# A change to a kernel

A Trainium2 kernel in raw Bass for eight cores. Each change is traced through the code before it is run; then its result is given, and at the end why.

## The inputs

From the reference program:

~~~python
kernel_name = 'mk_audio_tower_d1_tok_audfeat1024_r4_edd173'
~~~

The reference program's inputs, by name, type and shape, before any split over the cores:

~~~text
x: float32 [128, 250, 256]
L0_tok_w: float32 [256, 256]
L0_attn_time_maa_x: float32 [256]
L0_attn_time_maa_wkvrg: float32 [5, 256]
L0_attn_tm_w1: float32 [256, 160]
L0_attn_tm_w2: float32 [5, 32, 256]
L0_attn_time_decay: float32 [256]
L0_attn_td_w1: float32 [256, 64]
L0_attn_td_w2: float32 [64, 256]
L0_attn_time_faaaa: float32 [16, 16]
L0_attn_Wr: float32 [256, 256]
L0_attn_Wk: float32 [256, 256]
L0_attn_Wv: float32 [256, 256]
L0_attn_Wg: float32 [256, 256]
L0_attn_Wo: float32 [256, 256]
L0_attn_ln_w: float32 [256]
L0_attn_ln_b: float32 [256]
L0_ffn_combine_weights: float32 [2048, 8]
L0_ffn_top_idx: int32 [512, 8]
L0_ffn_W1: float32 [8, 256, 1024]
L0_ffn_b1: float32 [8, 1024]
L0_ffn_W2: float32 [8, 1024, 256]
L0_ffn_b2: float32 [8, 256]
~~~

## The kernel

This version passes the check below. Parts that the changes do not touch are left out, as marked.

~~~python
from contextlib import ExitStack
import concourse.bass as bass
from concourse import mybir
F32 = mybir.dt.float32
I32 = mybir.dt.int32
BF16 = mybir.dt.bfloat16
ALU = mybir.AluOpType
ACT = mybir.ActivationFunctionType
AX_X = mybir.AxisListType.X
P = 128
C = 256
NC = C // P
T = 125
B = 128
NCORES = 8
BL = B // NCORES
EPS = 1e-5
SIZES = (4, 4, 4, 4)
NG = len(SIZES)
assert sum(SIZES) == BL
STARTS = tuple(sum(SIZES[:g]) * T for g in range(NG))
GB = max(SIZES)
GT = GB * T
K = 16
HEADS = P // K
LORA = 32
NMIX = 5
DW = 64
UNITS = NC * K
BATCH = 4
BATCHES = UNITS // BATCH
QUAD = 32
VREP_RING, RING, RS_RING = 6, 4, 10
PADS, MADE = 3, 6
E, CAP, FF, NTOK = 8, 512, 1024, 2048
NF = FF // P
TPE = CAP // P
HALVES = 2
NH = NF // HALVES
W_RING = 2 * HALVES
EARLY = 5
MOE = "moe"
MSEQ = -(-NTOK // T)
MFULL = MSEQ // NCORES
MT = MFULL * T + NTOK - (MSEQ - 1) * T
MTILES = -(-MT // P)
PLACES = 104
PASSES = -(-MT // PLACES)
assert PLACES <= P
assert MSEQ == NCORES * MFULL + 1 and MT <= STARTS[NG - 2]
COL = {"maa_x": 0, "maa": NC, "decay": NC * 6, "u": NC * 7, "ln_w": NC * 8, "ln_b": NC * 9}
NPAR = NC * 10
AHEAD_SLOT = {"tok0": 0, "tok1": 1, "mean": 4, "var": 7}
AHEAD_STEP = {"gate": 3, "cent": 5, "xn": 9, "sx": 10, "xxx": 11}
DIFF_STEP = 26
FRONT_SLOT = {"m": 12, "m4": 13, "td": 20, "ww0": 23, "ww1": 23, "v0": 18, "v1": 19, "k0": 21, "k1": 22, "r0": 24, "r1": 25,
              **{f"delta{f}{c}": (17, 16, 15, 20, 23)[f] for f in range(NMIX) for c in range(NC)}}
ADD_TURN = {2: 1, 1: 2, 3: 3, 4: 4}
MIX_PART = {2: 0, 1: 1, 0: 2, 3: 0, 4: 1}
MIX_AFTER = {3: "v1", 4: "k1"}
LOAD_STEP = 10
GATE_SLOT = {"g0": 1, "g1": 2}
RUK_SLOT = {"ruk0": 3, "ruk1": 8}
TABLE_SLOTS = {**{(n, u): name for n in range(NG) for u, name in ((7, "exp"), (12, "tanh"), (22, "exp"), (31, "tanh"))},
               (NG - 1, 4): "gelu", (NG - 1, 8): "exp", (NG - 1, 12): "gelu", (NG - 1, 28): "gelu",
               (NG, 4): "gelu", (NG, 9): "exp", (NG, 11): "gelu", (NG, 27): "exp", (NG, 29): "gelu", (NG + 1, 8): "exp"}
SCAN_SLOT = {"var0": 27}
TAIL_SLOT = {"var1": 9, "out0": 18, "out1": 20}
TAKE_0, TAKE_1 = 23, 7
YLAG = 5
FRONT_BANKS, TAIL_BANKS = 4, 1
NORM_WALK = 2
NORM_SLOT = {"mean": 22, "var": 25, "turn0": 28, "turn1": 29, "turn2": 30}
EXPERT_AT = [(n * UNITS + u) for n, u in ((NG - 1, 4), (NG - 1, 13), (NG - 1, 19), (NG, 4), (NG, 11), (NG, 16), (NG, 21), (NG, 26))]
PICK_LAG, GATHER_LAG, HALF_LAG, OUT_LAG = -4, -2, 2, 4
LISTS_SLOT, SPREAD_SLOT = (3, 6, 8, 10, 13, 15, 18, 20), 0
LOAD_AT = {(1, 3): 0, (1, 13): 1, (1, 23): 2, (3, 1): 3}
SCATTER_SLOT = {6: (0, 1), 10: (2, 3, 4), 14: (5, 6, 7)}
LAST_WALK = NG + 1
def walks():
    def at(g):
        return g if 0 <= g < NG else None
    return [(at(s + 1), at(s + 1), at(s), at(s - 1)) for s in range(-1, NG + 1)]
def due(n, u, lag):
    return [e for e in range(E) if EXPERT_AT[e] + lag == n * UNITS + u]
def pe_uses(kind):
    uses = []
    for n, (ahead, front, scan, tail) in enumerate(walks()):
# ... lines 89 to 103 left out
FRONT_TURN = {(use, g): n for n, (_, _, use, g) in enumerate(pe_uses("front"))}
TAIL_TURN = {(use, g): n for n, (_, _, use, g) in enumerate(pe_uses("tail"))}
def value_of(u):
    return u % BATCH * (K // BATCH) + u % K // BATCH
def lora_rows(f):
    first = f * LORA if f < NMIX - 1 else (f - 1) * LORA
    return slice(first, first + LORA)
def wait(eng, sem, value):
    if value > 0:
        eng.wait_ge(sem, value)
def tower(nc, d):
    with ExitStack() as ctx:
        def sb(name, shape, dt=F32):
            return ctx.enter_context(nc.sbuf_tensor(name, shape, dt))
        def ps(name):
            return ctx.enter_context(nc.psum_tensor(name, [P, 512], F32))
        def sem(name):
            return ctx.enter_context(nc.semaphore(name))
# ... lines 122 to 135 left out
        def ahead_part(first, chunks):
            return ahead_buf[:, first * GT:(first + chunks) * GT].rearrange("p (c n) -> p c n", n=GT)
# ... lines 138 to 143 left out
        xn = sb("xn", [P, NC, GB, T + 1])
# ... lines 145 to 153 left out
        gate = sb("gate", [P, 2, NC, GT])
# ... lines 155 to 160 left out
        y_sq = sb("y_sq", [P, NC, GT])
# ... lines 162 to 182 left out
        o_rows = sb("o_rows", [P, E, C])
        flat_weights = weights[:].rearrange("p s n -> p (s n)")
        same = flat_weights[:, 0:E * TPE * MT // 2].bitcast(BF16).rearrange("p (t n) -> p t n", n=MT)
# ... lines 186 to 190 left out
        W_PART = NC * FF // HALVES
# ... lines 192 to 220 left out
        rows_zeroed = sem("rows_zeroed")
# ... lines 222 to 224 left out
        outputs_padded = sem("outputs_padded")
# ... lines 226 to 247 left out
        xn_ready = sem("xn_ready")
        sx_ready = sem("sx_ready")
        xxx_ready = sem("xxx_ready")
        xf_ready = sem("xf_ready")
        xw_ready = sem("xw_ready")
        decay_ready = sem("decay_ready")
        r_copied = sem("r_copied")
        vrep_loaded = [sem(f"vrep_loaded{n}") for n in range(VREP_RING)]
# ... lines 256 to 264 left out
        yrstd_ready = sem("yrstd_ready")
        yn_ready = sem("yn_ready")
        affine_ready = sem("affine_ready")
        z_ready = sem("z_ready")
        stored = sem("stored")
        x_dram = d["x"].rearrange("a (c p) n -> p (a c) n", p=P)
        out_dram = d["out"].rearrange("(c p) n -> p c n", p=P)
        def place(use, g):
            if (use, g) in FRONT_TURN:
                turn, n = divmod(FRONT_TURN[use, g], FRONT_BANKS)
                return front_bank[n], turn, front_filled[n], front_read[n]
            turn, n = divmod(TAIL_TURN[use, g], TAIL_BANKS)
            return tail_bank[n], turn, tail_filled[n], tail_read[n]
        def bank_of(use, g):
            return place(use, g)[0]
        def read_sem(use, g):
            return place(use, g)[3]
        def free(eng, use, g):
            _, turn, _, read = place(use, g)
            wait(eng, read, turn)
        def filled(eng, use, g):
            _, turn, fill, _ = place(use, g)
            wait(eng, fill, turn + 1)
        def was_read(eng, use, g):
            _, turn, _, read = place(use, g)
            wait(eng, read, turn + 1)
        def cols(g):
            return MT if g == MOE else SIZES[g] * T
        def by_seq(ap):
            return ap.rearrange("p (b t) -> p b t", t=T)
        def moe_cols(g):
            return min(max(MT - STARTS[g], 0), cols(g))
        def stores(count):
            return sum(moe_cols(g) < cols(g) for g in range(max(count, 0)))
        def rows_of(j):
            return min(P, MT - j * P)
        def load_unit(eng, unit):
            e, half = divmod(unit, HALVES)
            for part in range(2):
                eng.dma_start(weights[:, unit % W_RING, part * W_PART:(part + 1) * W_PART],
                              d["W"][e % E, half, :, part * W_PART:(part + 1) * W_PART]) \
                    .then_inc(w_loaded[unit % W_RING], 16)
        def load_lists(eng, e):
            part, at = wide[e % E]
            lists = d["lists"][e % E].rearrange("a n -> (a n)")
            eng.dma_start(part[:, at:at + 2 * MT], lists.unsqueeze(0).to_broadcast([P, 2 * MT])) \
                .then_inc(lists_wide[e % E], 16)
        def if_overflow(engine):
            engine.wait_ge(flag_ready, 1)
            return engine.If(engine.value_load(overflow[0:1, 0:1], min_val=0, max_val=1) > 0)
        block = ctx.enter_context(nc.Block())
        def each_slot(eng_slot):
            for n, stages in enumerate(walks()):
                for u in range(UNITS):
                    eng_slot(n, u, *stages)
        def load_x(eng, g):
            eng.dma_start(x_in[:, :, 0:cols(g)], x_dram[:, :, STARTS[g]:STARTS[g] + cols(g)]).then_inc(x_loaded, 16)
        def load_square(eng, tile, name, done):
            eng.dma_start(tile[:], d[name].rearrange("(c p) n -> p c n", p=P)).then_inc(done, 16)
        SMALL = 1 + NMIX + 2 + 4
        def x_f(f):
            return mixed[:, MIX_PART[f]]
        def make_diff(engine, g):
            engine.tensor_tensor(diff[:, :, 0:cols(g)], x_in[:, 0:NC, 0:cols(g)], x_in[:, NC:2 * NC, 0:cols(g)],
                                 ALU.subtract).then_inc(diff_ready, 1)
        def make_sx(engine, g):
            for c in range(NC):
                last = engine.tensor_tensor(by_seq(sx[:, c, 0:cols(g)]), xn[:, c, 0:SIZES[g], 0:T],
                                            xn[:, c, 0:SIZES[g], 1:T + 1], ALU.subtract)
            last.then_inc(sx_ready, 1)
        @block.sync
        def _(sp):
            load_x(sp, 0)
            sp.dma_start(ids, d["ids"]).then_inc(lists_ready, 16)
            sp.dma_start(idx[:], d["idx"]).then_inc(lists_ready, 16)
            sp.dma_start(own_w, d["own_w"]).then_inc(lists_ready, 16)
            sp.dma_start(ident[:], d["ident"]).then_inc(lists_ready, 16)
            load_square(sp, tm_w1, "tm_w1", small_ready)
            sp.wait_ge(zeroed, PADS)
            for f in range(NMIX):
                sp.dma_start(tm_w2[lora_rows(f), f, :], d["tm_w2"][f * LORA:(f + 1) * LORA, :]).then_inc(small_ready, 16)
            sp.dma_start(td_w1[:, :, 0:DW], d["td_w1"].rearrange("(c p) n -> p c n", p=P)).then_inc(small_ready, 16)
            sp.dma_start(td_w2[0:DW, :], d["td_w2"]).then_inc(small_ready, 16)
            load_square(sp, w_k, "Wk", big_ready)
            load_square(sp, w_r, "Wr", big_ready)
            sp.dma_start(slots[:], d["slots"]).then_inc(biases_ready, 16)
            sp.dma_start(slot_col[:], d["slot_col"]).then_inc(biases_ready, 16)
            sp.dma_start(b1[:], d["b1"].rearrange("p (e n) -> p e n", e=E)).then_inc(biases_ready, 16)
            sp.dma_start(b2[:], d["b2"]).then_inc(biases_ready, 16)
            def spread_values(u, g):
                c, v = u // K, value_of(u)
                if u % K == 0:
                    sp.wait_ge(v_stored[g % 2][c], 16 * (g // 2 + 1))
                wait(sp, kv_ready, g * UNITS + u - VREP_RING + 1)
                rows = d["v_rows"][g % 2, c, v * HEADS:(v + 1) * HEADS, 0:cols(g)]
                at = (g * UNITS + u) % VREP_RING
                sp.dma_start(vrep[:, at, 0:cols(g)], rows.unsqueeze(0).to_broadcast([K, HEADS, cols(g)])) \
                    .then_inc(vrep_loaded[at], 16)
            def slot(n, u, ahead, front, scan, tail):
                if scan is not None:
                    spread_values(u, scan)
                if n == 0 and u == UNITS - 1:
                    sp.wait_ge(pos_ready, 1)
                    for part, source in enumerate((scale8, pos8)):
                        sp.dma_start(d["lists"][:, part, :], source[:]).then_inc(lists_stored, 16)
            each_slot(slot)
            sp.wait_ge(moe_summed, NC)
            sp.dma_start(out_dram[:, :, 0:MT], h_moe[:]).then_inc(moe_stored, 16)
            sp.wait_ge(moe_stored, 16)
        @block.tensor
        def _(pe):
            pe.wait_ge(made, MADE)
            pe.wait_ge(tok_ready, 16)
            def dense(use, g, weights, moving):
                bank, _, fill, _ = place(use, g)
                free(pe, use, g)
                for i in range(NC):
                    last = nc.tensor.matmul(bank[:, 0:cols(g)], weights(i), moving(i)[:, 0:cols(g)],
                                            start=(i == 0), stop=(i == NC - 1))
                last.then_inc(fill, 1)
            def single(use, g, weights, moving):
                bank, _, fill, _ = place(use, g)
                free(pe, use, g)
                nc.tensor.matmul(bank[:, 0:cols(g)], weights, moving[:, 0:cols(g)], start=True, stop=True) \
                    .then_inc(fill, 1)
            def choose_rows():
                pe.wait_ge(picks_made, E + 1)
                for t in range(E * TPE):
                    if t % TPE == 0:
                        pe.wait_ge(same_ready, t // TPE + 1)
                    last = nc.tensor.matmul(y_ps[0:E, 0:MT], row_of[:, t // TPE, :], same[:, t, :],
                                            start=(t == 0), stop=(t == E * TPE - 1))
                last.then_inc(counted, 1)
            def turn_places():
                pe.wait_ge(pos_ready, 1)
                for j in range(MTILES):
                    rows = slice(j * P, j * P + rows_of(j))
                    nc.tensor.transpose(y_ps[0:rows_of(j), j * E:(j + 1) * E], pos8[:, rows], ident[0:E, 0:E])
                at = MTILES * E
                nc.tensor.transpose(y_ps[0:1, at:at + E], most8[:], ident[0:E, 0:E]).then_inc(turned, 1)
# ... lines 405 to 423 left out
            def gather(e):
                pe.wait_ge(pick_ready, e + 1)
                if e == 0:
                    for j in range(MTILES):
                        was_read(pe, f"turn{j}", MOE)
                bank, _, fill, _ = place(f"gather{e}", MOE)
                free(pe, f"gather{e}", MOE)
                for i in range(NC):
                    for j in range(MTILES):
                        last = nc.tensor.matmul(bank[:, i * PLACES:(i + 1) * PLACES], x_rows[:, j, i * P:(i + 1) * P],
                                                pick[:, e % 2, j, :], start=(j == 0), stop=(j == MTILES - 1))
                last.then_inc(fill, 1)
# ... lines 436 to 448 left out
            def second_layer(e):
                bank, _, fill, _ = place(f"o{e}", MOE)
                free(pe, f"o{e}", MOE)
                for n in range(NF):
                    if n % NH == 0:
                        was_read(pe, f"h{n // NH}_{e}", MOE)
                    unit = e * HALVES + n // NH
                    last = nc.tensor.matmul(bank[0:PLACES, 0:C], hid[:, n, :], w2[:, unit % W_RING, n % NH, :],
                                            start=(n == 0), stop=(n == NF - 1))
                last.then_inc(fill, 1)
            def scatter(e):
                if e == 0:
                    pe.wait_ge(biases_ready, 16 * 4)
                    pe.wait_ge(scanned, NG * UNITS)
                    for c in range(NC):
                        nc.tensor.matmul(sum_banks[c][:, 0:MT], b2[:, c * P:(c + 1) * P], scale8[:], start=True,
# ... lines 465 to 471 left out
            def moe_use(use):
                if use in NORM_SLOT:
                    norm_use(use, MOE)
                elif use.startswith("gather"):
                    gather(int(use[6:]))
                elif use.startswith("h"):
                    first_layer(int(use[3:]), int(use[1]))
                else:
                    second_layer(int(use[1:]))
            def front_use(use, g):
# ... lines 482 to 500 left out
                    was_read(pe, "m" if f < NMIX - 1 else "m4", g)
                    single(use, g, tm_w2[:, f, out], m_a if f < NMIX - 1 else m_b)
                elif use == "td":
                    wait(pe, xw_ready, g + 1)
                    dense(use, g, lambda i: td_w1[:, i, :], lambda i: x_f(0)[:, i, :])
                elif use in ("ww0", "ww1"):
                    was_read(pe, "td", g)
                    single(use, g, td_w2[:, out], td_h)
                else:
                    f, weight = {"k": (1, w_k), "v": (2, w_v), "r": (3, w_r), "g": (4, w_g)}[use[0]]
                    wait(pe, xf_ready, g * (NMIX - 1) + ADD_TURN[f])
                    if g == 0:
                        pe.wait_ge(big_ready, 16 * 4)
                        if use[0] == "v":
                            pe.wait_ge(w_v_ready, 1)
                    dense(use, g, lambda i: weight[:, i, out], lambda i: x_f(f)[:, i, :])
            def tail_use(use, g):
                c = int(use[-1])
                if use in ("ruk0", "ruk1"):
                    was_read(pe, f"r{c}", g)
                    single(use, g, head_u[:, c, :], rk[:, c, :])
                elif use in ("var0", "var1"):
                    wait(pe, y_squared, g * NC + c + 1)
                    single(use, g, head_mean[:], y_sq[:, c, :])
                else:
                    wait(pe, z_ready, g * NC + NC)
                    dense(use, g, lambda i: w_o[:, i, c * P:(c + 1) * P], lambda i: y[:, i, :])
            def sum_keys(b, g):
                c, j = divmod(b, K // BATCH)
                wait(pe, rs_ready, g * UNITS + (b + 1) * BATCH)
                if j == 0:
                    wait(pe, y_read, g * NC + c)
                for q in range(BATCH):
                    u = b * BATCH + q
                    last = nc.tensor.matmul(y_ps[q * QUAD:(q + 1) * QUAD, 0:cols(g)], value_sum[:, j, :],
                                            rs[:, (g * UNITS + u) % RS_RING, 0:cols(g)], start=(j == 0),
                                            stop=(j == K // BATCH - 1))
                last.then_inc(y_part, 1)
            uses = [(n, slot, use, g, kind, f) for kind, f in (("front", front_use), ("tail", tail_use))
                    for n, slot, use, g in pe_uses(kind)]
            def slot(n, u, ahead, front, scan, tail):
                if n == 0 and u == AHEAD_SLOT["var"] + 1:
                    choose_rows()
                if n == 0 and u == FRONT_SLOT["m4"] + 1:
                    turn_places()
                b, off = divmod(u - YLAG, BATCH)
                if off == BATCH - 1:
                    if b >= 0 and scan is not None:
                        sum_keys(b, scan)
                    if b < 0 and tail is not None:
                        sum_keys(BATCHES + b, tail)
                for walk, at, use, g, kind, emit in uses:
                    if (walk, at) == (n, u):
                        if g == MOE:
                            moe_use(use)
                        else:
                            emit(use, g)
                if n == LAST_WALK:
                    for e in SCATTER_SLOT.get(u, ()):
                        scatter(e)
# ... lines 561 to 569 left out
        def _(dve):
# ... lines 571 to 578 left out
            nc.vector.memset(state[:, :, 0:1], 0.0).then_inc(made, 1)
            nc.vector.memset(xn[:, :, :, 0:1], 0.0).then_inc(made, 1)
            def set_up():
                dve.wait_ge(small_ready, 16 * SMALL)
                dve.wait_ge(params_ready, 16)
                for c in range(NC):
                    u_col = params[:, COL["u"] + c:COL["u"] + c + 1]
                    nc.vector.tensor_scalar(head_u[:, c, :], head_to_value[:], u_col, None, ALU.mult)
                nc.vector.tensor_scalar(head_mean[:], head_mean[:], 1.0 / K, None, ALU.mult)
                by_head = w_v[:].rearrange("p i (o v h) -> p (i o) h v", o=NC, h=HEADS)
                nc.vector.tensor_reduce(w_v_sum[:], by_head, AX_X, ALU.add).then_inc(w_v_summed, 1)
                dve.wait_ge(w_v_summed, 1)
                for n in range(NC * NC):
                    total = w_v_sum[:, n].unsqueeze(2).to_broadcast([P, HEADS, K])
                    last = nc.vector.scalar_tensor_tensor(by_head[:, n], total, -1.0 / K, by_head[:, n], ALU.mult,
                                                          ALU.add)
                last.then_inc(w_v_ready, 1)
            def compare_lists(first, last_expert):
                if first == 0:
                    dve.wait_ge(lists_ready, 16 * 4)
                    nc.vector.tensor_copy(idx_f[:], idx[:]).then_inc(count_step, 1)
                    dve.wait_ge(count_step, 1)
                for t in range(first * TPE, last_expert * TPE):
                    last = nc.vector.tensor_scalar(same[:, t, :], ids, idx_f[:, t:t + 1], None, ALU.is_equal)
                    if t % TPE == TPE - 1:
                        last.then_inc(same_ready, 1)
            def place_rows():
                dve.wait_ge(counted, 1)
                count = y_ps[0:E, 0:MT]
                nc.vector.memset(o_rows[P - QUAD:, :, :], 0.0).then_inc(outputs_padded, 1)
                nc.vector.memset(ones8, 1.0).then_inc(count_step, 1)
                nc.vector.tensor_tensor(scale8[:], count, own_w, ALU.mult).then_inc(count_step, 1)
                nc.vector.tensor_scalar(present, count, 1.0, None, ALU.min).then_inc(count_step, 1)
                dve.wait_ge(count_step, 4)
                nc.vector.tensor_tensor_scan(places, ones8, present, 0.0, ALU.mult, ALU.add).then_inc(count_step, 1)
                dve.wait_ge(count_step, 5)
                nc.vector.tensor_tensor(places, places, present, ALU.mult).then_inc(count_step, 1)
                dve.wait_ge(count_step, 6)
                nc.vector.tensor_reduce(most8[:], places, AX_X, ALU.max)
                nc.vector.tensor_scalar(pos8[:], places, -1.0, None, ALU.add).then_inc(pos_ready, 1)
            def take_places():
                nc.vector.memset(pos_t[:], -1.0).then_inc(turned_read, 1)
                dve.wait_ge(turned, 1)
                dve.wait_ge(turned_read, 1)
                for j in range(MTILES):
                    rows = rows_of(j)
                    nc.vector.tensor_copy(pos_t[0:rows, j, :], y_ps[0:rows, j * E:(j + 1) * E])
                at = MTILES * E
                nc.vector.tensor_reduce(most[:], y_ps[0:1, at:at + E], AX_X, ALU.max).then_inc(turned_read, 1)
                dve.wait_ge(turned_read, 2)
                nc.vector.tensor_scalar(overflow[:], most[:], float(PLACES), None, ALU.is_gt).then_inc(flag_ready, 1)
            def make_pick(e):
                if e >= 2:
                    filled(dve, f"gather{e - 2}", MOE)
                nc.vector.tensor_tensor(pick[:, e % 2], slots[:, 0:PLACES].unsqueeze(1).to_broadcast([P, MTILES, PLACES]),
                                        pos_t[:, :, e % E:e % E + 1].to_broadcast([P, MTILES, PLACES]),
                                        ALU.is_equal).then_inc(pick_ready, 1)
            def make_spread(e):
                dve.wait_ge(lists_wide[e % E], 16 * (e // E + 1))
                wait(dve, scattered, e - E + 1)
                nc.vector.scalar_tensor_tensor(spread[:, e % E], pos_wide[e % E], slot_col[:],
                                               scale_wide[e % E], ALU.is_equal, ALU.mult) \
                    .then_inc(spread_made, 1)
# ... lines 642 to 656 left out
            def scan_unit(u, g):
                if u == 0:
                    wait(dve, decay_ready, g * NC + NC)
                wait(dve, kv_ready, g * UNITS + u + 1)
                wait(dve, rs_ready, g * UNITS + u + 1 - RING)
                if u % K == 0:
                    w = w_s[:, u // K, 0:SIZES[g]].rearrange("p b t -> p (b t)")
                else:
                    wait(dve, w_placed, g * NC + u // K + 1)
                    w = w_ps[:, 0:cols(g)]
                nc.vector.tensor_tensor_scan(state[:, u % RING, 1:cols(g) + 1], w,
                                             kv[:, 0:cols(g)],
                                             0.0, ALU.mult, ALU.add).then_inc(scanned, 1)
            def take_y(c, g):
                wait(dve, y_part, g * BATCHES + (c + 1) * (K // BATCH))
                if g > 0:
                    filled(dve, "out1", g - 1)
                nc.vector.tensor_tensor(y[:, c, 0:cols(g)], y_ps[:, 0:cols(g)], y_now[:, c, 0:cols(g)],
                                        ALU.add).then_inc(y_read, 1)
            def slot(n, u, ahead, front, scan, tail):
                if n == 0 and u == 0:
# ... lines 678 to 681 left out
                    compare_lists(EARLY, E)
                if n == 0 and u == FRONT_SLOT["m"]:
                    set_up()
                    place_rows()
                if n == 0 and u == FRONT_SLOT["m4"] + 1:
                    take_places()
                if n == NORM_WALK and u == NORM_SLOT["mean"] + 1:
                    filled(dve, "mean", MOE)
# ... lines 690 to 706 left out
                    scan_unit(u, scan)
                if scan is not None:
                    for c in range(NC):
                        if u == RUK_SLOT[f"ruk{c}"] + 1:
                            use = f"ruk{c}"
                            filled(dve, use, scan)
                            was_read(dve, f"v{c}", scan)
                            wait(dve, y_read, (scan - 1) * NC + c + 1)
                            nc.vector.tensor_tensor(y_now[:, c, 0:cols(scan)], bank_of(use, scan)[:, 0:cols(scan)],
                                                    v_f[:, c, 0:cols(scan)], ALU.mult) \
                                .then_inc(read_sem(use, scan), 1)
                    if u == TAKE_0:
                        take_y(0, scan)
                if tail is not None:
                    g = tail
                    if u == TAKE_1:
                        take_y(1, g)
                    for c in range(NC):
                        use = f"out{c}"
                        if u == TAIL_SLOT[use] + 1:
                            filled(dve, use, g)
                            wait(dve, res_ready, g + 1)
                            first = moe_cols(g)
# ... lines 730 to 738 left out
                if front is not None:
# ... lines 740 to 748 left out
                                nc.vector.scalar_tensor_tensor(x_f(f)[:, c, 0:cols(g)], bank_of(use, g)[:, 0:cols(g)],
                                                               maa, sx[:, c, 0:cols(g)], ALU.add, ALU.mult) \
                                    .then_inc(read_sem(use, g), 1)
                    for c in range(NC):
                        if u == FRONT_SLOT[f"r{c}"] + 1:
                            use = f"r{c}"
                            wait(dve, r_copied, g * NC + c + 1)
                            was_read(dve, "k1", g)
# ... lines 757 to 759 left out
                if ahead is not None:
                    g = ahead
                    if u == AHEAD_STEP["gate"]:
                        was_read(dve, "tok0", g)
                        was_read(dve, "tok1", g)
                        nc.vector.scalar_tensor_tensor(th[:, :, 0:cols(g)], th[:, :, 0:cols(g)], 1.0,
                                                       diff[:, :, 0:cols(g)], ALU.add, ALU.mult).then_inc(gated, 1)
                        wait(dve, gated, g + 1)
                        nc.vector.scalar_tensor_tensor(h2[:, :, 0:cols(g)], x_in[:, NC:2 * NC, 0:cols(g)], 2.0,
                                                       th[:, :, 0:cols(g)], ALU.mult, ALU.add).then_inc(h_ready, 1)
                    if u == AHEAD_STEP["cent"]:
                        filled(dve, "mean", g)
                        mean = bank_of("mean", g)[:, 0:cols(g)].unsqueeze(1).to_broadcast([P, NC, cols(g)])
                        nc.vector.tensor_tensor(cent[:, :, 0:cols(g)], h2[:, :, 0:cols(g)], mean, ALU.subtract) \
                            .then_inc(read_sem("mean", g), 1)
                    if u == AHEAD_STEP["xn"]:
                        wait(dve, rstd_ready, g + 1)
                        wait(dve, xf_ready, g * (NMIX - 1))
                        for c in range(NC):
                            last = nc.vector.tensor_tensor(xn[:, c, 0:SIZES[g], 1:T + 1], by_seq(cent[:, c, 0:cols(g)]),
                                                           by_seq(rstd[:, 0:cols(g)]), ALU.mult)
# ... lines 781 to 811 left out
        def _(pool):
            nc.gpsimd.memset(row_of[:], 0.0).then_inc(picks_made, 1)
            nc.gpsimd.memset(x_rows[:], 0.0).then_inc(rows_zeroed, 1)
            pool.wait_ge(picks_made, 1)
            for e in range(E):
                nc.gpsimd.memset(row_of[:, e, e:e + 1], 1.0).then_inc(picks_made, 1)
            pool.wait_ge(made, MADE)
            def read_state(u, g):
                wait(pool, scanned, g * UNITS + u + 1)
                if u == 0:
                    wait(pool, r_copied, g * NC + NC)
                wait(pool, y_part, (g * UNITS + u - RS_RING) // BATCH + 1)
                r = r_s[:, g % 2, u // K, 0:SIZES[g]].rearrange("p b t -> p (b t)")
                nc.gpsimd.tensor_tensor(rs[:, (g * UNITS + u) % RS_RING, 0:cols(g)], r,
                                        state[:, u % RING, 0:cols(g)], ALU.mult) \
                    .then_inc(rs_ready, 1)
            def normalise(c, g):
                wait(pool, yrstd_ready, g * NC + c + 1)
                nc.gpsimd.tensor_tensor(y[:, c, 0:cols(g)], y[:, c, 0:cols(g)], y_sq[:, c, 0:cols(g)],
                                        ALU.mult).then_inc(yn_ready, 1)
            def apply_gate(c, g):
                wait(pool, affine_ready, g * NC + c + 1)
                was_read(pool, f"g{c}", g)
                nc.gpsimd.tensor_tensor(y[:, c, 0:cols(g)], y[:, c, 0:cols(g)],
                                        gate[:, g % 2, c, 0:cols(g)], ALU.mult).then_inc(z_ready, 1)
            def slot(n, u, ahead, front, scan, tail):
                if scan is not None and u >= 2:
                    read_state(u - 2, scan)
                if u < 2 and tail is not None:
                    read_state(UNITS - 2 + u, tail)
                if scan is not None and u == SCAN_SLOT["var0"] + 3:
                    normalise(0, scan)
                if tail is not None:
                    if u == TAIL_SLOT["var1"] + 3:
                        normalise(1, tail)
                    for c in range(NC):
                        if u == (3, TAIL_SLOT["var1"] + 6)[c]:
                            apply_gate(c, tail)
                if ahead is not None:
                    g = ahead
                    if u == DIFF_STEP and g + 1 < NG:
                        wait(pool, x_loaded, 16 * (g + 2))
                        make_diff(nc.gpsimd, g + 1)
                    if u == AHEAD_STEP["sx"] and g > 0:
                        wait(pool, xn_ready, g + 1)
                        make_sx(nc.gpsimd, g)
                if front is not None:
                    g = front
                    for f in range(NMIX):
                        if u == FRONT_SLOT[f"delta{f}0"] + 2:
                            was_read(pool, f"delta{f}0", g)
                            was_read(pool, f"delta{f}1", g)
                            for c in range(NC):
                                last = nc.gpsimd.tensor_tensor(by_seq(x_f(f)[:, c, 0:cols(g)]),
                                                               by_seq(x_f(f)[:, c, 0:cols(g)]),
                                                               xn[:, c, 0:SIZES[g], 1:T + 1], ALU.add)
                            last.then_inc(xf_ready if f else xw_ready, 1)
            each_slot(slot)
        @block.scalar
        def _(act):
            def tanh_tables():
                nc.scalar.preload_act_table_set("silu_and_others")
# ... lines 874 to 878 left out
            act.dma_start(head_to_value[:], d["head_to_value"]).then_inc(small_ready, 16)
            act.dma_start(value_sum[:], d["value_sum"].rearrange("p (j m) -> p j m", m=QUAD)).then_inc(small_ready, 16)
            load_square(act, w_g, "Wg", big_ready)
            load_square(act, w_o, "Wo", big_ready)
            TABLES = {"tanh": "silu_and_others", "exp": "natural_log_exp_and_others", "gelu": "gelu_apprx_tanh_and_others"}
            act.wait_ge(made, MADE)
            def column(name, c):
                return params[:, COL[name] + c:COL[name] + c + 1]
            def inverse_root(out, use, g, eps, done):
                filled(act, use, g)
                nc.scalar.activation(out, bank_of(use, g)[:, 0:cols(g)], ACT.Ln, bias=eps[:]).then_inc(read_sem(use, g), 1)
                was_read(act, use, g)
                nc.scalar.activation(out, out, ACT.Exp, scale=-0.5).then_inc(done, 1)
            def place_keys(c, g):
                was_read(act, f"k{c}", g)
                wait(act, kv_ready, g * UNITS + c * K)
                nc.scalar.copy(k_ps[:, 0:cols(g)], k_s[:, c, 0:cols(g)]).then_inc(k_placed, 1)
            def place_decays(c, g):
                wait(act, decay_ready, g * NC + c + 1)
                wait(act, scanned, g * UNITS + c * K)
                nc.scalar.copy(w_ps[:, 0:cols(g)], w_s[:, c, 0:SIZES[g]].rearrange("p b t -> p (b t)")) \
                    .then_inc(w_placed, 1)
            def square(c, g):
                wait(act, y_read, g * NC + c + 1)
                wait(act, yn_ready, (g - 1) * NC + c + 1)
                nc.scalar.activation(y_sq[:, c, 0:cols(g)], y[:, c, 0:cols(g)], ACT.Square).then_inc(y_squared, 1)
            def take_rows(e):
                use = f"gather{e}"
                filled(act, use, MOE)
                if e >= 2:
                    filled(act, f"h{HALVES - 1}_{e - 2}", MOE)
                nc.scalar.copy(x_got[:, e % 2, :], bank_of(use, MOE)[:, 0:NC * PLACES]).then_inc(read_sem(use, MOE), 1)
            def gelu(e, half):
                use = f"h{half}_{e}"
                filled(act, use, MOE)
                if e > 0:
                    filled(act, f"o{e - 1}", MOE)
                for n in range(half * NH, (half + 1) * NH):
                    at = n % NH * PLACES
                    last = nc.scalar.activation(hid[:, n, :], bank_of(use, MOE)[:, at:at + PLACES], ACT.Gelu_apprx_tanh,
                                                bias=b1[:, e % E, n:n + 1])
                last.then_inc(read_sem(use, MOE), 1)
            def take_outputs(e):
                filled(act, f"o{e}", MOE)
                act.wait_ge(outputs_padded, 1)
                wait(act, scattered, e - E + 1)
                nc.scalar.copy(o_rows[0:PLACES, e % E, :], bank_of(f"o{e}", MOE)[0:PLACES, 0:C]) \
                    .then_inc(read_sem(f"o{e}", MOE), 1)
            def slot(n, u, ahead, front, scan, tail):
# ... lines 928 to 933 left out
                if n == NORM_WALK:
                    for j in range(MTILES):
                        use = f"turn{j}"
                        if u == NORM_SLOT[use] + 1:
                            act.wait_ge(rows_zeroed, 1)
                            filled(act, use, MOE)
                            nc.scalar.copy(x_rows[0:rows_of(j), j, :], bank_of(use, MOE)[0:rows_of(j), 0:C]) \
# ... lines 941 to 943 left out
                if scan is not None:
                    g = scan
                    for c in range(NC):
                        use = f"g{c}"
                        if u == GATE_SLOT[use] + 1:
                            wait(act, z_ready, (g - 1) * NC)
                            filled(act, use, g)
                            nc.scalar.activation(gate[:, g % 2, c, 0:cols(g)], bank_of(use, g)[:, 0:cols(g)], ACT.Silu) \
# ... lines 952 to 959 left out
                if tail is not None:
# ... lines 961 to 963 left out
                    if u == TAIL_SLOT["var1"] + 1:
                        inverse_root(y_sq[:, 1, 0:cols(g)], "var1", g, eps1, yrstd_ready)
                    for c in range(NC):
                        if u == (0, TAIL_SLOT["var1"] + 4)[c]:
                            wait(act, yn_ready, g * NC + c + 1)
                            nc.scalar.activation(y[:, c, 0:cols(g)], y[:, c, 0:cols(g)], ACT.Identity,
                                                 bias=column("ln_b", c), scale=column("ln_w", c)).then_inc(affine_ready, 1)
                    if u == TAIL_SLOT["out1"] + 3 and moe_cols(g) < cols(g):
                        was_read(act, "out0", g)
                        was_read(act, "out1", g)
                        first = moe_cols(g)
# ... lines 975 to 983 left out
                if n == NG and u in LISTS_SLOT:
                    e = LISTS_SLOT.index(u)
                    if e == 0:
                        act.wait_ge(lists_stored, 16 * 2)
                        filled(act, "g1", NG - 1)
                        act.wait_ge(res_ready, NG)
                    load_lists(act, e)
                for e in due(n, u, GATHER_LAG + 1):
# ... lines 992 to 1000 left out
                if front is not None:
# ... lines 1002 to 1007 left out
                    if u == FRONT_SLOT["ww0"] + 1:
                        if g > 0:
                            wait(act, w_placed, g * NC)
                            wait(act, scanned, (g - 1) * UNITS + K + 1)
                        for c in range(NC):
                            use = f"ww{c}"
# ... lines 1014 to 1087 left out
def core_sequences():
    rest = list(range(MSEQ, B))
    cores = []
    for j in range(NCORES):
        own = list(range(j * MFULL, (j + 1) * MFULL)) + ([MSEQ - 1] if j == 0 else [])
        cores.append(own + [rest.pop(0) for _ in range(BL - len(own))])
    return cores
def kernel(**inputs):
# ... lines 1096 to 1098 left out
    def get(name):
        return np.asarray(inputs[name])
    def columns(a):
        return a.reshape(-1, P).T
# ... lines 1103 to 1133 left out
    cores = core_sequences()
# ... lines 1135 to 1147 left out
    d = {name[3:]: nc.dram_tensor(name, a.shape, mybir.dt.from_np(a.dtype), kind="ExternalInput").ap()
         for name, a in in_maps[0].items()}
    d["v_rows"] = nc.dram_tensor("v_rows", (2, NC, P, GT), F32, kind="Internal").ap()
    d["lists"] = nc.dram_tensor("lists", (E, 2, MT), F32, kind="Internal").ap()
    d["out"] = nc.dram_tensor("out", (C, BL * T), F32, kind="ExternalOutput").ap()
# ... lines 1153 to 1159 left out
~~~

## The check

Each version is built for the chip and then run in the instruction-level simulator with its race detector on. The run must end, and the outputs must be finite and agree with the reference within bounds. A version can fail by a data race, a semaphore race, a deadlock, NaN or inf, wrong values, a read of memory that it has not written, or a refusal by the build. The simulator fills memory that was never written with NaN and refuses most reads of bytes that still belong to an earlier tile.

## Change 1, to the kernel above

~~~diff
--- before.py
+++ after.py
@@ -53,25 +53,27 @@
 AHEAD_SLOT = {"tok0": 0, "tok1": 1, "mean": 4, "var": 7}
 AHEAD_STEP = {"gate": 3, "cent": 5, "xn": 9, "sx": 10, "xxx": 11}
 DIFF_STEP = 26
-FRONT_SLOT = {"m": 12, "m4": 13, "td": 20, "ww0": 23, "ww1": 23, "v0": 18, "v1": 19, "k0": 21, "k1": 22, "r0": 24, "r1": 25,
-              **{f"delta{f}{c}": (17, 16, 15, 20, 23)[f] for f in range(NMIX) for c in range(NC)}}
-ADD_TURN = {2: 1, 1: 2, 3: 3, 4: 4}
-MIX_PART = {2: 0, 1: 1, 0: 2, 3: 0, 4: 1}
-MIX_AFTER = {3: "v1", 4: "k1"}
+FRONT_SLOT = {"m": 12, "m4": 18, "td": 17, "ww0": 20, "ww1": 20, "v0": 18, "v1": 19, "k0": 21, "k1": 22, "r0": 24, "r1": 25,
+              **{f"delta{f}{c}": (14, 16, 15, 19, 23)[f] for f in range(NMIX) for c in range(NC)}}
+RK_LAG, NOW_LAG, OUT_ADD_LAG = 3, 2, 2
+PLACES_STEP = {"place": 19, "turn": 24, "take": 26}
+MIX_PART = {0: 0, 2: 1, 1: 2, 3: 0, 4: 1}
+MIX_AFTER = {3: "td", 4: "v1"}
 LOAD_STEP = 10
 GATE_SLOT = {"g0": 1, "g1": 2}
 RUK_SLOT = {"ruk0": 3, "ruk1": 8}
-TABLE_SLOTS = {**{(n, u): name for n in range(NG) for u, name in ((7, "exp"), (12, "tanh"), (22, "exp"), (31, "tanh"))},
-               (NG - 1, 4): "gelu", (NG - 1, 8): "exp", (NG - 1, 12): "gelu", (NG - 1, 28): "gelu",
-               (NG, 4): "gelu", (NG, 9): "exp", (NG, 11): "gelu", (NG, 27): "exp", (NG, 29): "gelu", (NG + 1, 8): "exp"}
+TABLE_SLOTS = {**{(n, u): name for n in range(NG) for u, name in ((7, "exp"), (12, "tanh"), (20, "exp"), (31, "tanh"))},
+               (NG - 1, 4): "gelu", (NG - 1, 8): "exp", (NG - 1, 12): "gelu", (NG - 1, 29): "gelu", (NG - 1, 31): "gelu",
+               (NG, 4): "gelu", (NG, 9): "exp", (NG, 11): "gelu", (NG, 28): "exp", (NG, 29): "gelu", (NG + 1, 8): "exp"}
 SCAN_SLOT = {"var0": 27}
 TAIL_SLOT = {"var1": 9, "out0": 18, "out1": 20}
 TAKE_0, TAKE_1 = 23, 7
+NORM_STEP, AFFINE_STEP, GATE_STEP = (2, 12), (3, 13), (5, 15)
 YLAG = 5
 FRONT_BANKS, TAIL_BANKS = 4, 1
 NORM_WALK = 2
 NORM_SLOT = {"mean": 22, "var": 25, "turn0": 28, "turn1": 29, "turn2": 30}
-EXPERT_AT = [(n * UNITS + u) for n, u in ((NG - 1, 4), (NG - 1, 13), (NG - 1, 19), (NG, 4), (NG, 11), (NG, 16), (NG, 21), (NG, 26))]
+EXPERT_AT = [(n * UNITS + u) for n, u in ((NG - 1, 4), (NG - 1, 13), (NG - 1, 28), (NG, 5), (NG, 11), (NG, 16), (NG, 21), (NG, 26))]
 PICK_LAG, GATHER_LAG, HALF_LAG, OUT_LAG = -4, -2, 2, 4
 LISTS_SLOT, SPREAD_SLOT = (3, 6, 8, 10, 13, 15, 18, 20), 0
 LOAD_AT = {(1, 3): 0, (1, 13): 1, (1, 23): 2, (3, 1): 3}
@@ -248,8 +250,7 @@
         xn_ready = sem("xn_ready")
         sx_ready = sem("sx_ready")
         xxx_ready = sem("xxx_ready")
-        xf_ready = sem("xf_ready")
-        xw_ready = sem("xw_ready")
+        xf_added = [sem(f"xf_added{f}") for f in range(NMIX)]
         decay_ready = sem("decay_ready")
         r_copied = sem("r_copied")
         vrep_loaded = [sem(f"vrep_loaded{n}") for n in range(VREP_RING)]
@@ -327,6 +328,27 @@
         def make_diff(engine, g):
             engine.tensor_tensor(diff[:, :, 0:cols(g)], x_in[:, 0:NC, 0:cols(g)], x_in[:, NC:2 * NC, 0:cols(g)],
                                  ALU.subtract).then_inc(diff_ready, 1)
+        def add_xn(engine, f, g):
+            for c in range(NC):
+                was_read(engine, f"delta{f}{c}", g)
+                last = engine.tensor_tensor(by_seq(x_f(f)[:, c, 0:cols(g)]), by_seq(x_f(f)[:, c, 0:cols(g)]),
+                                            xn[:, c, 0:SIZES[g], 1:T + 1], ALU.add)
+            last.then_inc(xf_added[f], 1)
+        def normalise(engine, c, g):
+            wait(engine, yrstd_ready, g * NC + c + 1)
+            engine.tensor_tensor(y[:, c, 0:cols(g)], y[:, c, 0:cols(g)], y_sq[:, c, 0:cols(g)],
+                                 ALU.mult).then_inc(yn_ready, 1)
+        def apply_gate(engine, c, g):
+            wait(engine, affine_ready, g * NC + c + 1)
+            was_read(engine, f"g{c}", g)
+            engine.tensor_tensor(y[:, c, 0:cols(g)], y[:, c, 0:cols(g)],
+                                 gate[:, g % 2, c, 0:cols(g)], ALU.mult).then_inc(z_ready, 1)
+        def finish_y(engine, u, g):
+            for c in range(NC):
+                if u == NORM_STEP[c]:
+                    normalise(engine, c, g)
+                if u == GATE_STEP[c]:
+                    apply_gate(engine, c, g)
         def make_sx(engine, g):
             for c in range(NC):
                 last = engine.tensor_tensor(by_seq(sx[:, c, 0:cols(g)]), xn[:, c, 0:SIZES[g], 0:T],
@@ -501,14 +523,14 @@
                     was_read(pe, "m" if f < NMIX - 1 else "m4", g)
                     single(use, g, tm_w2[:, f, out], m_a if f < NMIX - 1 else m_b)
                 elif use == "td":
-                    wait(pe, xw_ready, g + 1)
+                    wait(pe, xf_added[0], g + 1)
                     dense(use, g, lambda i: td_w1[:, i, :], lambda i: x_f(0)[:, i, :])
                 elif use in ("ww0", "ww1"):
                     was_read(pe, "td", g)
                     single(use, g, td_w2[:, out], td_h)
                 else:
                     f, weight = {"k": (1, w_k), "v": (2, w_v), "r": (3, w_r), "g": (4, w_g)}[use[0]]
-                    wait(pe, xf_ready, g * (NMIX - 1) + ADD_TURN[f])
+                    wait(pe, xf_added[f], g + 1)
                     if g == 0:
                         pe.wait_ge(big_ready, 16 * 4)
                         if use[0] == "v":
@@ -541,7 +563,7 @@
             def slot(n, u, ahead, front, scan, tail):
                 if n == 0 and u == AHEAD_SLOT["var"] + 1:
                     choose_rows()
-                if n == 0 and u == FRONT_SLOT["m4"] + 1:
+                if n == 0 and u == PLACES_STEP["turn"]:
                     turn_places()
                 b, off = divmod(u - YLAG, BATCH)
                 if off == BATCH - 1:
@@ -605,7 +627,6 @@
             def place_rows():
                 dve.wait_ge(counted, 1)
                 count = y_ps[0:E, 0:MT]
-                nc.vector.memset(o_rows[P - QUAD:, :, :], 0.0).then_inc(outputs_padded, 1)
                 nc.vector.memset(ones8, 1.0).then_inc(count_step, 1)
                 nc.vector.tensor_tensor(scale8[:], count, own_w, ALU.mult).then_inc(count_step, 1)
                 nc.vector.tensor_scalar(present, count, 1.0, None, ALU.min).then_inc(count_step, 1)
@@ -682,8 +703,7 @@
                     compare_lists(EARLY, E)
                 if n == 0 and u == FRONT_SLOT["m"]:
                     set_up()
-                    place_rows()
-                if n == 0 and u == FRONT_SLOT["m4"] + 1:
+                if n == 0 and u == PLACES_STEP["take"]:
                     take_places()
                 if n == NORM_WALK and u == NORM_SLOT["mean"] + 1:
                     filled(dve, "mean", MOE)
@@ -707,7 +727,7 @@
                     scan_unit(u, scan)
                 if scan is not None:
                     for c in range(NC):
-                        if u == RUK_SLOT[f"ruk{c}"] + 1:
+                        if u == RUK_SLOT[f"ruk{c}"] + NOW_LAG:
                             use = f"ruk{c}"
                             filled(dve, use, scan)
                             was_read(dve, f"v{c}", scan)
@@ -721,9 +741,11 @@
                     g = tail
                     if u == TAKE_1:
                         take_y(1, g)
+                    if tail == NG - 1:
+                        finish_y(nc.vector, u, tail)
                     for c in range(NC):
                         use = f"out{c}"
-                        if u == TAIL_SLOT[use] + 1:
+                        if u == TAIL_SLOT[use] + OUT_ADD_LAG:
                             filled(dve, use, g)
                             wait(dve, res_ready, g + 1)
                             first = moe_cols(g)
@@ -749,8 +771,12 @@
                                 nc.vector.scalar_tensor_tensor(x_f(f)[:, c, 0:cols(g)], bank_of(use, g)[:, 0:cols(g)],
                                                                maa, sx[:, c, 0:cols(g)], ALU.add, ALU.mult) \
                                     .then_inc(read_sem(use, g), 1)
+                            if g == 0 and f < 3:
+                                add_xn(nc.vector, f, g)
+                    if g == 0 and u == PLACES_STEP["place"]:
+                        place_rows()
                     for c in range(NC):
-                        if u == FRONT_SLOT[f"r{c}"] + 1:
+                        if u == FRONT_SLOT[f"r{c}"] + RK_LAG:
                             use = f"r{c}"
                             wait(dve, r_copied, g * NC + c + 1)
                             was_read(dve, "k1", g)
@@ -774,7 +800,8 @@
                             .then_inc(read_sem("mean", g), 1)
                     if u == AHEAD_STEP["xn"]:
                         wait(dve, rstd_ready, g + 1)
-                        wait(dve, xf_ready, g * (NMIX - 1))
+                        for f in range(NMIX):
+                            wait(dve, xf_added[f], g)
                         for c in range(NC):
                             last = nc.vector.tensor_tensor(xn[:, c, 0:SIZES[g], 1:T + 1], by_seq(cent[:, c, 0:cols(g)]),
                                                            by_seq(rstd[:, 0:cols(g)]), ALU.mult)
@@ -812,6 +839,9 @@
         def _(pool):
             nc.gpsimd.memset(row_of[:], 0.0).then_inc(picks_made, 1)
             nc.gpsimd.memset(x_rows[:], 0.0).then_inc(rows_zeroed, 1)
+            pool.wait_ge(rows_zeroed, 1)
+            nc.gpsimd.memset(o_rows[P - QUAD:, :, :], 0.0).then_inc(outputs_padded, 1)
+            pool.wait_ge(outputs_padded, 1)
             pool.wait_ge(picks_made, 1)
             for e in range(E):
                 nc.gpsimd.memset(row_of[:, e, e:e + 1], 1.0).then_inc(picks_made, 1)
@@ -825,28 +855,13 @@
                 nc.gpsimd.tensor_tensor(rs[:, (g * UNITS + u) % RS_RING, 0:cols(g)], r,
                                         state[:, u % RING, 0:cols(g)], ALU.mult) \
                     .then_inc(rs_ready, 1)
-            def normalise(c, g):
-                wait(pool, yrstd_ready, g * NC + c + 1)
-                nc.gpsimd.tensor_tensor(y[:, c, 0:cols(g)], y[:, c, 0:cols(g)], y_sq[:, c, 0:cols(g)],
-                                        ALU.mult).then_inc(yn_ready, 1)
-            def apply_gate(c, g):
-                wait(pool, affine_ready, g * NC + c + 1)
-                was_read(pool, f"g{c}", g)
-                nc.gpsimd.tensor_tensor(y[:, c, 0:cols(g)], y[:, c, 0:cols(g)],
-                                        gate[:, g % 2, c, 0:cols(g)], ALU.mult).then_inc(z_ready, 1)
             def slot(n, u, ahead, front, scan, tail):
                 if scan is not None and u >= 2:
                     read_state(u - 2, scan)
                 if u < 2 and tail is not None:
                     read_state(UNITS - 2 + u, tail)
-                if scan is not None and u == SCAN_SLOT["var0"] + 3:
-                    normalise(0, scan)
-                if tail is not None:
-                    if u == TAIL_SLOT["var1"] + 3:
-                        normalise(1, tail)
-                    for c in range(NC):
-                        if u == (3, TAIL_SLOT["var1"] + 6)[c]:
-                            apply_gate(c, tail)
+                if tail is not None and tail < NG - 1:
+                    finish_y(nc.gpsimd, u, tail)
                 if ahead is not None:
                     g = ahead
                     if u == DIFF_STEP and g + 1 < NG:
@@ -858,14 +873,8 @@
                 if front is not None:
                     g = front
                     for f in range(NMIX):
-                        if u == FRONT_SLOT[f"delta{f}0"] + 2:
-                            was_read(pool, f"delta{f}0", g)
-                            was_read(pool, f"delta{f}1", g)
-                            for c in range(NC):
-                                last = nc.gpsimd.tensor_tensor(by_seq(x_f(f)[:, c, 0:cols(g)]),
-                                                               by_seq(x_f(f)[:, c, 0:cols(g)]),
-                                                               xn[:, c, 0:SIZES[g], 1:T + 1], ALU.add)
-                            last.then_inc(xf_ready if f else xw_ready, 1)
+                        if u == FRONT_SLOT[f"delta{f}0"] + 2 and (g > 0 or f >= 3):
+                            add_xn(nc.gpsimd, f, g)
             each_slot(slot)
         @block.scalar
         def _(act):
@@ -964,11 +973,11 @@
                     if u == TAIL_SLOT["var1"] + 1:
                         inverse_root(y_sq[:, 1, 0:cols(g)], "var1", g, eps1, yrstd_ready)
                     for c in range(NC):
-                        if u == (0, TAIL_SLOT["var1"] + 4)[c]:
+                        if u == AFFINE_STEP[c]:
                             wait(act, yn_ready, g * NC + c + 1)
                             nc.scalar.activation(y[:, c, 0:cols(g)], y[:, c, 0:cols(g)], ACT.Identity,
                                                  bias=column("ln_b", c), scale=column("ln_w", c)).then_inc(affine_ready, 1)
-                    if u == TAIL_SLOT["out1"] + 3 and moe_cols(g) < cols(g):
+                    if u == TAIL_SLOT["out1"] + OUT_ADD_LAG + 1 and moe_cols(g) < cols(g):
                         was_read(act, "out0", g)
                         was_read(act, "out1", g)
                         first = moe_cols(g)
~~~

### Trace

1. The hunks, in order.
 - Constants: `m4` 13→18, `td` 20→17, `ww0`/`ww1` 23→20, deltas to (14,16,15,19,23). New `RK_LAG` 3, `NOW_LAG` 2, `OUT_ADD_LAG` 2, `PLACES_STEP`. `MIX_PART` and `MIX_AFTER` are remapped. `TABLE_SLOTS` is edited. Expert 2 moves to (3,28) and expert 3 to (4,5).
 - Semaphores: `xf_ready` and `xw_ready` become five `xf_added[f]`.
 - Helpers: `add_xn`, `normalise`, `apply_gate` and `finish_y` take an engine.
 - PE: waits use `xf_added`; `turn_places` moves to walk 0 slot 24.
 - DVE: the `o_rows` memset leaves `place_rows`; `place_rows` moves 12→19 and `take_places` 14→26. The `y_now`, output-add and `rk` steps come later. `add_xn` runs here for g=0, f<3; `finish_y` runs here for tail 3; the `xn` guard waits on all five semaphores.
 - Pool: `o_rows` memset at the start; the remaining adds and `finish_y`.
 - ACT: `AFFINE_STEP` is (3,13); the store slot stays 23.

2. `mixed` parts. f=0 and f=3 share part 0, f=2 and f=4 share part 1, and f=1 has part 2. Can f=3 overwrite part 0 while `td` reads it? PE issues `td` at 17 and `delta3` at 19, and DVE starts at 20 only once delta3 is filled. The Trainium skill's TensorE page says matmuls start and complete in program order, so `td` has finished reading; `MIX_AFTER[3]="td"` names the same fact. f=4 follows `v1` (19) through delta4 (23). For the next group, delta0 at 14 comes after r0/r1 (24, 25) and after g0/g1 (slots 1, 2 of that walk). Every reuse is behind a PE fill.

3. `xf_added[f]` has two producers: DVE for g=0, f<3 and Pool later. Can Pool's g=1 increment overtake DVE's first? DVE's `xn` step for g=1 runs `wait(dve, xf_added[f], g)`, value 1. PE's deltas for g=1 depend on that `xn`, and Pool's `was_read(engine, f"delta{f}{c}", g)` depends on those deltas. The increments are ordered. PE waits g+1: 1, 2, 3, 4, one increment per group. For the last group Pool supplies 4.

4. `add_xn` on DVE reads `x_f(f)[:, c]` written just before by the same engine. DVE's drain is no visibility fence. The wait is `was_read(engine, f"delta{f}{c}", g)`, which that writing instruction increments through `read_sem(use, g)`. For `xn`, the chain `xn`→`sx`→`xxx`→`m`→delta fill covers the bytes before the multiply can run. All operands are SBUF, also for Pool.

5. Tail values change engine at g=3. `yn_ready` gets 1..6 from Pool and 7, 8 from DVE; `z_ready` likewise. Could DVE's 7 precede Pool's 6? `take_y(0, 3)` does `filled(dve, "out1", 2)`, and `out1` of g=2 waits `z_ready` = 6. So Pool's last gate, and the normalise before it, are done. Within g=3: DVE normalises at slot 2 after `yrstd_ready` 7, ACT's affine at 3 waits `yn_ready` 7, DVE's gate at 5 waits `affine_ready` 7. The second chunk uses 12, 13, 15. `out0` at 18 waits `z_ready` 8. The counts close.

6. Moving normalise(0) from scan slot 30 to tail slot 2: does an ACT square wait for something later? `square` for chunk c waits `yn_ready` at (g-1)*2+c+1, which belongs to the previous group, normalised in slot 2 or 12 of the walk where it is tail. `square(0, g)` needs `take_y(0, g)`, slot 23, later than slot 2. `y[:, 0]` is rewritten only at 23 behind the `out1` fill. No cycle and no overwrite.

7. The single tail bank: ruk0@3, ruk1@8, var1@9, out0@18, out1@20, var0@27. `NOW_LAG` 2 puts the ruk1 read at DVE slot 10, so PE stops at var1 in slot 9. Does DVE reach slot 10 without PE's slot 9? Scan unit 10 waits `rs_ready` for unit 6 when the ring is 4; Pool does that in slot 8 and its `y_part` need is zero for this group. `take_y(1)` needs PE's slot 4 and `xn` needs var at PE slot 7. It gets there. out1@20 waits for the out0 read in DVE slot 20, which precedes the delta3 step and needs PE only up to 18. out1 is read at 22 and var0@27 follows. The `multiply` lines are left out, so their exact waits are not seen.

8. The four front banks, assuming slot order (`pe_uses` is left out): d10, d11, td, m4, v0, d30, d31, v1, ww0, ww1, k0, k1. v0 needs d10's bank read in DVE slot 17. d31 needs td read by ACT, about slot 18. ww0 needs v0; k0 needs d31, read in DVE slot 20. r0 is now read at 27: in walk 2 turn1@29 needs it, and turn2@30 needs r1, read at 28. In walk 3, h1_2@30 needs r0 and o2@(4,0) needs r1. g0@(4,1) needs gather2, read in ACT slot 27. The readers named here come earlier than their waiters.

9. Experts. Expert 2: pick 24, gather 26, h0 28, h1 30, o at (4,0). Expert 3: pick (4,1), gather 3, h0 5, h1 7, o 9. Expert 4 gathers at 9, the same slot as o3. That is a gap of 6, as between the old experts 1 and 2 (19-13), so the relation itself is not new, though the slot lines are left out. Expert 3 reuses `hid` only after `filled(act, "o2")`, and `x_got` parity 1 only after `h1_1`.

10. Decays. ACT's exp moves to slot 21 with waits `w_placed` ≥ 2g and `scanned` ≥ (g-1)·32+17. The second is scan unit 16, slot 16. The first is the copy unit 17 itself needs, so about slot 17. Both are behind slot 21. Tanh of `td` at 18 and of `m4` at 19 precede the exp table at 20.

11. Tables. (3,31) is now gelu, and Silu for g0/g1 runs at (4,2) and (4,3). If that set lacks Silu, is the value wrong? The ScalarE page states that a back-end pass places a load before every activation that needs one. That costs time only, unless the preload suppresses the pass; nothing printed does.

12. `place_rows` at 19. `count_step` goes 1 (idx), then 2, 3, 4, 5, 6: unchanged. `y_ps` keeps the counts from slot 8 until `turn_places` at 24, which waits `pos_ready`; `take_places` at 26 waits `turned`. SP stores the lists at 31 after `pos_ready`. The next `y_ps` writer, `sum_keys` in walk 1, depends on later scans. The storage of `ones8`, `present`, `places` and `own_w` is left out. If one is a view of a buffer the front fills between slots 12 and 19, this would fail; no printed line shows that.

13. The `o_rows` memset on Pool: start partition 96, 32 partitions, SBUF, legal. Its sole printed writer afterwards is `take_outputs`, rows 0:104, after `outputs_padded` ≥ 1. Partitions 104..127 stay zero and 96..103 are overwritten after the wait. `o_rows` is its own tensor, and `same` lives in `weights`, so no printed view overlaps it.

14. `rk` at 27/28: `ruk0`@3 and `ruk1`@8 of the next walk wait `was_read r{c}`. The store at slot 23 still waits both output reads. Removed `ADD_TURN` and the two old semaphores have no printed use left.

15. Weighing. No printed line breaks. The riskiest new access is DVE's in-place add on `mixed` for g=0, closed by the `was_read` in `add_xn`; next is the engine change at tail 3, closed by the `out1` wait. What remains is the unseen storage in step 12, a possible race or wrong value. The forecast is that the version passes.

Verdict before the run: it passes the check (chance of passing: 77 in 100).

### Result

The version passed the check. It also gave the right result on a Trainium2 chip.

## Why change 1 passed

A near version failed with a data race:

~~~text
RaceCondition: Serialization hazard (Pool instruction with Q7 core 6 writing SBUF partitions 96-111 then Pool instruction with Q7 core 0 writing SBUF partitions 96-111): the earlier instruction is Pool instruction #6 and engine Pool is only synchronized with Pool instructions through #4 when the current instruction issues; two Q7 cores both reading, or both writing, the same 16 SBUF partitions at the same time can corrupt data and hang the Pool engine (seen on trn2 hardware). Make the Pool engine wait for the earlier instruction's completion before it issues the current one.
Earlier instruction:
[cut]
~~~

From that version to this one:

~~~diff
--- before.py
+++ after.py
@@ -840,5 +840,7 @@
             nc.gpsimd.memset(row_of[:], 0.0).then_inc(picks_made, 1)
             nc.gpsimd.memset(x_rows[:], 0.0).then_inc(rows_zeroed, 1)
+            pool.wait_ge(rows_zeroed, 1)
             nc.gpsimd.memset(o_rows[P - QUAD:, :, :], 0.0).then_inc(outputs_padded, 1)
+            pool.wait_ge(outputs_padded, 1)
             pool.wait_ge(picks_made, 1)
             for e in range(E):
~~~

The easiest break was the new Pool memset of `o_rows[P - QUAD:, :, :]`. It starts at partition 96, and Q7 cores are counted from there, so core 0 writes 96-111 and core 1 writes 112-127. The full-height memsets of `row_of` and `x_rows` give 96-111 to core 6. The bytes are disjoint, but the deciding rule, which comes from the message, concerns partitions: two cores writing the same 16 partitions at once can corrupt data and hang Pool. The Trainium skill's GPSIMD page adds that consecutive Pool instructions are no barrier between cores.

The near version lacked both waits. Its message names core 6, then core 0, on 96-111, with Pool synchronized only through #4 while the earlier instruction is #6. The pair is cut; likely it is the `x_rows` memset and then the `o_rows` memset. `pool.wait_ge(rows_zeroed, 1)` orders that pair. `pool.wait_ge(outputs_padded, 1)` guards the opposite switch, from core 0 of the `o_rows` memset to core 6 of the full-height `row_of` column memsets. The old `pool.wait_ge(picks_made, 1)` covers only the first `row_of` memset. A version with just one of the two new waits was not run. Before the change the `o_rows` memset ran on `nc.vector`, so no Q7 core wrote it.

The trace in hindsight. The forecast was right. Step 13 met the riskiest line but checked only start partition, legality, the later writer `take_outputs` and overlap of bytes. It never named the two neighbouring waits or which Q7 core serves partitions 96-111, so the real risk stayed open, and step 15 ranked the `mixed` add highest instead. Steps 3 and 5, on the semaphores whose producer changes engine, closed with the right counts. Steps 7, 8, 9 and 12 leaned on left-out lines, and step 11 partly on a guess about table loads. The passing check and the right result on the chip settle, for this version, the doubts about the storage of `places` and its neighbours and about the Silu table.

To carry over. When a Pool instruction on a partial partition range is placed next to full-height ones, count Q7 cores from each operand's start partition.
